# A change to a kernel

A Trainium2 kernel in Tile for eight cores. Each change is traced through the code before it is run; then its result is given, and at the end why.

## The inputs

From the reference program:

~~~python
kernel_name = 'mk_recurrent_d2_jaxref_r8_bce96d'
~~~

The reference program's inputs, by name, type and shape, before any split over the cores:

~~~text
L0_attn_x: bfloat16 [16, 256, 128]
L0_attn_w_qkv: bfloat16 [128, 384]
L0_attn_b_qkv: bfloat16 [384]
L0_attn_w_out: bfloat16 [128, 128]
L0_attn_b_out: bfloat16 [128]
L0_attn_w1_rpe: bfloat16 [1, 32]
L0_attn_b1_rpe: bfloat16 [32]
L0_attn_w2_rpe: bfloat16 [32, 16]
L0_attn_b2_rpe: bfloat16 [16]
L0_ffn_router_weight: bfloat16 [8, 128]
L0_ffn_router_bias: bfloat16 [8]
L0_ffn_gate_up_proj: bfloat16 [8, 128, 512]
L0_ffn_gate_up_bias: bfloat16 [8, 512]
L0_ffn_down_proj: bfloat16 [8, 256, 128]
L0_ffn_down_bias: bfloat16 [8, 128]
L1_attn_qk_w: bfloat16 [128, 256]
L1_attn_qk_b: bfloat16 [256]
L1_attn_v_w: bfloat16 [128, 128]
L1_attn_cproj_w: bfloat16 [128, 128]
L1_attn_resid_gain: bfloat16 [1, 16, 1, 1]
L1_attn_skip_gain: bfloat16 [1, 16, 1, 1]
L1_attn_centre_gain: bfloat16 [1, 16, 1, 1]
L1_ffn_W: bfloat16 [128, 128]
L1_ffn_b: bfloat16 [128]
L1_ffn_V_r: bfloat16 [128, 32]
L1_ffn_C: bfloat16 [128, 32]
~~~

## The kernel

This version passes the check below.

~~~python
import math
import numpy as np
import ml_dtypes
import concourse.bass as bass
from concourse import mybir
A = mybir.ActivationFunctionType
ALU = mybir.AluOpType
AX = mybir.AxisListType
BF = mybir.dt.bfloat16
F32 = mybir.dt.float32
F16 = mybir.dt.float16
F32R = mybir.dt.float32r
PSUM = bass.MemoryType.PSUM
BIG = 3.0e38
RT8 = math.sqrt(8.0)
SB2SB = True
NWARM = 11
def input_shard_spec():
    return {"L0_attn_x": (("core_a", "core_b", "hbm"), None, None)}
def _consts():
    d = 255.0 - np.arange(512, dtype=np.float64)
    rel = np.sign(d) * np.log1p(np.abs(d))
    relc = np.broadcast_to(rel.astype(np.float32), (32, 512)).copy()
    ident = np.eye(128, dtype=np.float32)
    i = np.arange(128)
    u = np.arange(224) - 96
    m_qk = np.where(u[None, :] > (i % 32)[:, None], BIG, 0.0).astype(np.float32)
    cb = np.concatenate([ident, m_qk], axis=1).astype(ml_dtypes.bfloat16)
    k = np.arange(256)
    ut = np.where(k[:, None] <= k[None, :], -1.0 / (k[None, :] + 1.0), 0.0)
    ut = ut.reshape(2, 128, 256).transpose(1, 0, 2).reshape(128, 512).astype(np.float16)
    ones_pad = np.zeros((128, 160), np.float16)
    for g in range(4):
        ones_pad[:, 40 * g:40 * g + 8] = 1.0
    ch = np.concatenate([ut, ones_pad], axis=1)
    rep = (i % 32) // 8
    msk = np.stack([np.where(rep == 1, -1.0, 0.0), np.where(rep == 2, -1.0, 0.0)], axis=1)
    iota8 = np.broadcast_to(np.arange(8, dtype=np.float32), (128, 8))
    eps = np.full((128, 1), 1e-5)
    gm = (((i % 32) // 8)[:, None] == np.arange(4)[None, :]).astype(np.float64) / -RT8
    cf = np.concatenate([ident, msk, iota8, eps, gm], axis=1).astype(np.float32)
    return relc, cb, ch, cf
def kernel(tc, ins, outs):
    nc = tc.nc
    out = outs[0]
    relc_n, cb_n, ch_n, cf_n = _consts()
    relc_d = nc.inline_tensor(relc_n, name="c_rel")
    cb_d = nc.inline_tensor(cb_n, name="c_bf")
    ch_d = nc.inline_tensor(ch_n, name="c_h")
    cf_d = nc.inline_tensor(cf_n, name="c_f")
    from contextlib import ExitStack
    ctx = ExitStack()
    W = ctx.enter_context(tc.tile_pool(name="wts", bufs=1))
    wk = ctx.enter_context(tc.tile_pool(name="work", bufs=3))
    dr = ctx.enter_context(tc.tile_pool(name="dram", bufs=1, space=bass.MemoryType.DRAM))
    pB = ctx.enter_context(tc.tile_pool(name="pB", bufs=8, space=PSUM))
    def T(shape, dt, name):
        return W.tile(shape, dt, name=name)
    def bank():
        return pB.tile([128, 512], F32, name="B")
    mm = nc.tensor.matmul
    tr = nc.tensor.transpose
    V = nc.vector
    S = nc.scalar
    G = nc.gpsimd
    ld = nc.sync.dma_start
    x = T([128, 2, 2, 128], BF, "x")
    rp = T([33, 18], BF, "rp")
    relc = T([32, 512], F32, "relc")
    cf = T([128, 143], F32, "cf")
    idf = cf[:, 0:128]
    nmq, nmk = cf[:, 128:129], cf[:, 129:130]
    iota8 = cf[:, 130:138]
    eps = cf[:, 138:139]
    gm = cf[:, 139:143]
    wqkv = T([128, 384], BF, "wqkv")
    rows = T([128, 1024], BF, "rows")
    cb = T([128, 352], BF, "cb")
    idb = cb[:, 0:128]
    m_qk = cb[:, 128:352]
    rw = T([8, 128], BF, "rw")
    gub = T([8, 512], BF, "gub")
    dnb = T([8, 128], BF, "dnb")
    gup = T([128, 8, 512], BF, "gup")
    dwn = T([128, 8, 2, 128], BF, "dwn")
    wo = T([128, 128], BF, "wo")
    qkw = T([128, 256], BF, "qkw")
    vw = T([128, 128], BF, "vw")
    cw = T([128, 128], BF, "cw")
    fw = T([128, 128], BF, "fw")
    vc = T([128, 64], BF, "vc")
    gains = T([128, 3, 16], BF, "gains")
    qkb = T([128, 2], BF, "qkb")
    qkbf = T([128, 6], F32, "qkbf")
    idh = T([128, 128], F16, "idh")
    ch = T([128, 672], F16, "ch")
    onesp = ch[:, 512:672]
    V.memset(rows[:].bitcast(F32), 0.0)
    def row(lo, n, nm):
        ld(out=rows[0:1, lo:lo + n], in_=ins[nm].rearrange("(o j) -> o j", o=1))
    ld(out=x[:], in_=ins["L0_attn_x"].rearrange("b (p c) d -> p b c d", c=2))
    ld(out=rp[0:32, 0:1], in_=ins["L0_attn_w1_rpe"].rearrange("o j -> j o"))
    ld(out=rp[0:32, 1:2], in_=ins["L0_attn_b1_rpe"].rearrange("(j o) -> j o", o=1))
    ld(out=rp[0:32, 2:18], in_=ins["L0_attn_w2_rpe"][:, :])
    ld(out=rp[32:33, 2:18], in_=ins["L0_attn_b2_rpe"].rearrange("(o j) -> o j", o=1))
    nc.scalar.dma_start(out=relc[:], in_=relc_d[:, :])
    nc.scalar.dma_start(out=cf[:], in_=cf_d[:, :])
    nc.scalar.dma_start(out=wqkv[:], in_=ins["L0_attn_w_qkv"][:, :])
    row(0, 384, "L0_attn_b_qkv")
    ld(out=cb[:], in_=cb_d[:, :])
    ld(out=rw[:], in_=ins["L0_ffn_router_weight"][:, :])
    row(896, 8, "L0_ffn_router_bias")
    ld(out=gub[:], in_=ins["L0_ffn_gate_up_bias"][:, :])
    gsrc = ins["L0_ffn_gate_up_proj"].rearrange("e d n -> d e n")
    ld(out=gup[:, 0:2], in_=gsrc[:, 0:2])
    ld(out=gup[:, 2:8], in_=gsrc[:, 2:8])
    ld(out=dnb[:], in_=ins["L0_ffn_down_bias"][:, :])
    def late_loads():
        ld(out=dwn[:], in_=ins["L0_ffn_down_proj"].rearrange("e (p c) h -> p e c h", c=2))
        ld(out=ch[:], in_=ch_d[:, :])
        ld(out=wo[:], in_=ins["L0_attn_w_out"][:, :])
        row(384, 128, "L0_attn_b_out")
        row(512, 128, "L1_ffn_b")
        ld(out=qkb[:], in_=ins["L1_attn_qk_b"].rearrange("(c p) -> p c", p=128))
        ld(out=qkw[:], in_=ins["L1_attn_qk_w"][:, :])
        ld(out=vw[:], in_=ins["L1_attn_v_w"][:, :])
        ld(out=cw[:], in_=ins["L1_attn_cproj_w"][:, :])
        ld(out=fw[:], in_=ins["L1_ffn_W"][:, :])
        ld(out=vc[:, 0:32], in_=ins["L1_ffn_V_r"][:, :])
        ld(out=vc[:, 32:64], in_=ins["L1_ffn_C"][:, :])
        for gi, nm in enumerate(["resid", "skip", "centre"]):
            ld(out=gains[:, gi],
               in_=ins["L1_attn_%s_gain" % nm].rearrange("o h a b -> o (h a b)").broadcast_to([128, 16]))
    ones = T([128, 512], BF, "ones")
    G.memset(ones[:].bitcast(F32), float(np.array([0x3f803f80], np.uint32).view(np.float32)[0]))
    zeros = T([128, 128], BF, "zeros")
    G.memset(zeros[:], 0.0)
    def heat(banks, n):
        for bk in banks:
            mm(bk[:, 0:n], zeros[:], ones[:, 0:n], start=False, stop=False, skip_group_check=True)
    def preheat(bk, n):
        for _ in range(n):
            mm(bk[:, 256:512], zeros[:], ones[:, 0:256], start=True, stop=True, skip_group_check=True)
    hr = T([33, 512], F32, "hr")
    G.memset(hr[32:33, :], 1.0)
    wq_a = T([128, 4, 4, 4, 8], BF, "wqa")
    wk_a = T([128, 4, 4, 4, 8], BF, "wka")
    bq_a = T([128, 4, 4, 4, 8], BF, "bqa")
    bk_a = T([128, 4, 4, 4, 8], BF, "bka")
    for t in (wq_a, wk_a):
        V.memset(t[:].rearrange("d g r k i -> d (g r k i)").bitcast(F32), 0.0)
    for t in (bq_a, bk_a):
        G.memset(t[:].rearrange("d g r k i -> d (g r k i)").bitcast(F32), 0.0)
    mpad = T([128, 2, 4, 2, 4, 32], BF, "mpad")
    nm1 = T([128, 2, 3, 4, 4], F32, "nm1")
    Vp = T([128, 2, 2, 4, 160], F16, "Vp")
    Vp1 = T([128, 2, 2, 4, 160], F16, "Vp1")
    phase_a = ctx.enter_context(ExitStack())
    phase_a.enter_context(tc.manual_schedule(engines={mybir.EngineType.Activation}))
    S.preload_act_table_set("natural_log_exp_and_others")
    wps = bank()
    for _ in range(NWARM):
        mm(wps[:], ones[:, 0:128], ones[:], start=True, stop=True)
    def ln_stats(b, src, st, mv):
        for c in range(2):
            V.bn_stats(st[:, b, c], src[:, b, c])
            V.bn_aggr(mv[:, b, c], st[:, b, c])
    st0 = T([128, 2, 2, 6], F32, "st0")
    mv0 = T([128, 2, 2, 2], F32, "mv0")
    rs0 = T([128, 2, 2], F32, "rs0")
    xn = T([128, 2, 2, 128], F32, "xn")
    xh = T([128, 2, 256], F16, "xh")
    xl = T([128, 2, 256], F16, "xl")
    for b in range(2):
        ln_stats(b, x, st0, mv0)
    rpf = T([33, 18], F32, "rpf")
    V.tensor_copy(rpf[0:32, 0:2], rp[0:32, 0:2])
    V.tensor_scalar(rpf[:, 2:18], rp[:, 2:18], RT8, None, ALU.mult)
    S.activation(hr[0:32, :], relc[:], A.Relu, bias=rpf[0:32, 1:2], scale=rpf[0:32, 0:1])
    gps = bank()
    mm(gps[0:16, :], rpf[:, 2:18], hr[:], start=True, stop=True)
    S.activation(rs0[:], mv0[:, :, :, 1], A.Ln, bias=eps)
    S.activation(rs0[:], rs0[:], A.Exp, scale=-0.5)
    ghl = T([16, 2, 512], BF, "ghl")
    S.activation(ghl[:, 0], gps[0:16, :], A.Copy)
    V.tensor_tensor(ghl[:, 1], gps[0:16, :], ghl[:, 0], ALU.subtract)
    hank = []
    if SB2SB:
        for g in range(4):
            w = T([128, 992], BF, "hank%d" % g)
            s = ghl[g:g + 1]
            ps_ = s.ap[0][0]
            src = bass.AP(s.tensor, s.offset, [[4 * ps_, 4], [1, 32], [1, 992]])
            ld(out=w[:], in_=src)
            hank.append(w)
    else:
        gd = dr.tile([16, 2, 512], BF, name="gd")
        ld(out=gd[:], in_=ghl[:])
        for g in range(4):
            w = T([128, 992], BF, "hank%d" % g)
            base = gd[g]
            src = bass.AP(base.tensor, base.offset, [[4096, 4], [1, 32], [1, 992]])
            ld(out=w[:], in_=src)
            hank.append(w)
    late_loads()
    for b in range(2):
        tp = bank()
        for c in range(2):
            V.tensor_scalar(xn[:, b, c], x[:, b, c], mv0[:, b, c, 0:1], rs0[:, b, c:c + 1], ALU.subtract, ALU.mult)
            tr(tp[:, c * 128:(c + 1) * 128], xn[:, b, c], idf)
        src_v = tp[:, 0:256].rearrange("d (c p) -> d c p", c=2)
        hv = xh[:, b].rearrange("d (p c) -> d c p", c=2)
        S.activation(hv, src_v, A.Copy)
        V.tensor_tensor(xl[:, b].rearrange("d (p c) -> d c p", c=2), src_v, hv, ALU.subtract)
    xh2 = xh[:].rearrange("d b t -> d (b t)")
    xl2 = xl[:].rearrange("d b t -> d (b t)")
    for rep in range(3):
        V.tensor_copy(wq_a[:, :, :, rep, :], wqkv[:, 0:128].rearrange("d (r g i) -> d g r i", r=4, g=4))
        V.tensor_copy(wk_a[:, :, :, rep, :], wqkv[:, 128:256].rearrange("d (r g i) -> d g r i", r=4, g=4))
        G.tensor_copy(bq_a[0:1, :, :, rep, :], rows[0:1, 0:128].rearrange("d (r g i) -> d g r i", r=4, g=4))
        G.tensor_copy(bk_a[0:1, :, :, rep, :], rows[0:1, 128:256].rearrange("d (r g i) -> d g r i", r=4, g=4))
    G.memset(bk_a[0:1, :, :, 3, 0:1], -1.0)
    zero32 = lambda t: G.memset(t, 0.0)
    zero32(mpad[:].rearrange("p b g t r i -> p (b g t r i)").bitcast(F32))
    zero32(Vp[:].rearrange("p b k r i -> p (b k r i)").bitcast(F32))
    zero32(Vp1[:].rearrange("p b k r i -> p (b k r i)").bitcast(F32))
    dnb2 = T([8, 128], F16, "dnb2")
    rwT = T([128, 8], BF, "rwT")
    gb = T([128, 2, 2, 8], F32, "gb")
    lg = T([128, 4, 8], F32, "lg")
    t8 = T([128, 4, 8], F32, "t8")
    ix = T([128, 4, 8], mybir.dt.uint32, "ix")
    ixf = T([128, 4, 8], F32, "ixf")
    ex = T([128, 4, 8], F32, "ex")
    sm = T([128, 4], F32, "sm")
    mk = T([128, 4, 8], F32, "mk")
    cwt = T([128, 4, 8], F32, "cwt")
    cwT = T([8, 512], F16, "cwT")
    cwb = T([128, 8, 512], F16, "cwb")
    cwd = dr.tile([8, 512], F16, name="cwd")
    def router_logits():
        tps = bank()[:].bitcast(BF)
        tr(tps[:, 0:8], rw[:], idb[0:8, 0:8])
        for k, off in enumerate([0, 256]):
            for c in range(2):
                tr(tps[:, 8 + 16 * k + 8 * c:16 + 16 * k + 8 * c], gub[:, off + c:off + 256:2], idb[0:8, 0:8])
        V.tensor_copy(rwT[:], tps[:, 0:8])
        V.tensor_scalar(gb[:, 0], tps[:, 8:24].rearrange("p (c e) -> p c e", c=2), 1.702, None, ALU.mult)
        V.tensor_scalar(gb[:, 1], tps[:, 24:40].rearrange("p (c e) -> p c e", c=2), 1.0, None, ALU.add)
        lps = bank()
        for b in range(2):
            for c in range(2):
                o = lps[:, 16 * b + 8 * c:16 * b + 8 * c + 8]
                mm(o, xh[:, b, c:256:2], rwT[:], start=True, stop=False)
                mm(o, xl[:, b, c:256:2], rwT[:], start=False, stop=False)
                mm(o, ones[:, 0:128], rows[:, 896:904], start=False, stop=True)
        V.tensor_copy(lg[:], lps[:, 0:32].rearrange("p (t e) -> p t e", t=4))
        for t in range(4):
            V.max(t8[:, t], lg[:, t])
        V.tensor_tensor(ex[:], lg[:], t8[:, :, 0:1].broadcast_to([128, 4, 8]), ALU.subtract)
        S.activation(ex[:], ex[:], A.Exp)
        for t in range(4):
            V.max_index(ix[:, t], t8[:, t], lg[:, t])
        V.tensor_copy(ixf[:], ix[:])
        for t in range(4):
            V.tensor_scalar(mk[:, t], iota8, ixf[:, t, 0:1], None, ALU.is_equal)
            V.scalar_tensor_tensor(mk[:, t], iota8, ixf[:, t, 1:2], mk[:, t], ALU.is_equal, ALU.add)
        V.tensor_reduce(out=sm[:], in_=ex[:], axis=AX.X, op=ALU.add)
        V.reciprocal(sm[:], sm[:])
        V.tensor_tensor(cwt[:], ex[:], mk[:], ALU.mult)
        V.tensor_tensor(cwt[:], cwt[:], sm[:].unsqueeze(2).broadcast_to([128, 4, 8]), ALU.mult)
    def router_bc():
        ps = bank()
        for t in range(4):
            tr(ps[0:8, 128 * t:128 * t + 128], cwt[:, t], idf)
        cv = cwT[:].rearrange("e (b p c) -> e b c p", b=2, c=2)
        V.tensor_scalar(cv, ps[0:8, :].rearrange("e (b c p) -> e b c p", b=2, c=2), 1.0 / 1.702, None, ALU.mult)
        V.tensor_scalar(dnb2[:], dnb[:], 1.702, None, ALU.mult)
        ld(out=cwd[:], in_=cwT[:])
        ld(out=cwb[:], in_=bass.AP(cwd[:].tensor, cwd[:].offset, [[0, 128], [512, 8], [1, 512]]))
    Qa = [T([128, 2, 256], F32R, "qa%d" % g) for g in range(4)]
    Ka = [T([128, 2, 256], F32R, "ka%d" % g) for g in range(4)]
    def proj(g):
        for which in range(2):
            wa, ba = (wq_a, bq_a) if which == 0 else (wk_a, bk_a)
            ps = bank()
            lw = wa[:, g].rearrange("d r k i -> d (r k i)")
            lb = ba[:, g].rearrange("d r k i -> d (r k i)")
            rev = slice(None, None, -1) if which == 0 else slice(None)
            mm(ps[:], lw, xh[:, :, rev], start=True, stop=False)
            mm(ps[:], lw, xl[:, :, rev], start=False, stop=False)
            mm(ps[:], lb, ones[:], start=False, stop=True)
            hi = wk.tile([128, 512], F32R, name="qkhi", bufs=2)
            S.activation(hi[:], ps[:], A.Copy)
            dst = (Qa if which == 0 else Ka)[g]
            V.scalar_tensor_tensor(dst[:].rearrange("p b t -> p (b t)"), hi[:].bitcast(F32), nmq if which == 0 else nmk, ps[:], ALU.mult, ALU.add)
    def vproj():
        for b in range(2):
            ps = bank()
            for kt in range(2):
                o = ps[:, 128 * kt:128 * kt + 128]
                mm(o, xh[:, b, 128 * kt:128 * kt + 128], wqkv[:, 256:384], start=True, stop=False)
                mm(o, ones[:, 0:128], rows[:, 256:384], start=False, stop=True)
            for kt in range(2):
                V.tensor_copy(
                    Vp[:, b, kt].rearrange("p r (g i) -> p r g i", g=4)[:, :, :, 0:8],
                    ps[:, 128 * kt:128 * kt + 128].rearrange("p (r g i) -> p r g i", r=4, g=4))
    def id32(r):
        return idb[32 * r:32 * r + 32, 32 * r:32 * r + 32]
    ALL = ((0, 1, 2, 3),)
    HALF = ALL
    def bias_mm(banks, g, rs):
        for a in range(2):
            for j in range(4):
                for r in rs:
                    w = hank[g][32 * r:32 * r + 32, 512 * a + 32 * j:512 * a + 32 * j + 384]
                    src = bass.AP(w.tensor, w.offset, [list(w.ap[0]), [128, 2], [1, 256]])
                    mm(banks[r][32 * j:32 * j + 32, :].rearrange("p (k t) -> p k t", k=2), id32(r), src,
                       start=False, stop=(a == 1), skip_group_check=True)
    def mask_mm(banks, mt):
        for j in range(4):
            for r in range(4):
                ps = banks[r][32 * j:32 * j + 32, 0:384]
                dst = bass.AP(ps.tensor, ps.offset, [list(ps.ap[0]), [256, 2], [1, 128]])
                src = mt[32 * r:32 * r + 32, 96 - 32 * j:224 - 32 * j].unsqueeze(1).broadcast_to([32, 2, 128])
                mm(dst, id32(r), src, start=False, stop=True, skip_group_check=True)
    bk = {}
    def p1_l0(b, g, parts=HALF):
        banks = [bank() for _ in range(4)]
        q, k = Qa[g], Ka[g]
        for rs in parts:
            for qt in range(2):
                for r in rs:
                    p0 = 32 * r
                    mm(banks[r][:, 256 * qt:256 * qt + 256], q[p0:p0 + 32, b, 128 * qt:128 * qt + 128], k[p0:p0 + 32, b, :],
                       start=(qt == 0), stop=False, skip_group_check=True)
            bias_mm(banks, g, rs)
            if b == 0 and g == 3:
                heat([banks[r] for r in rs], 512)
        bk[b, g] = banks
    def rd_l0(b, g):
        banks = bk[b, g]
        for r in range(4):
            V.tensor_reduce(out=mpad[:, b, g, :, r, 24], in_=banks[r][:].rearrange("p (t k) -> p t k", t=2), axis=AX.X, op=ALU.max)
    def pass1_l0(b, g):
        p1_l0(b, g, ALL)
        rd_l0(b, g)
    mts = {}
    def m_rows(key, mp, b, g2):
        ps = bank()[:].bitcast(BF)
        for i in range(2):
            for qt in range(2):
                tr(ps[:, 256 * i + 128 * qt:256 * i + 128 * qt + 128], mp[:, b, g2 + i, qt].rearrange("p r i -> p (r i)"), idb)
        for i in range(2):
            V.tensor_tensor(Qa[g2 + i][:, b], Qa[g2 + i][:, b].bitcast(F32), ps[:, 256 * i:256 * i + 256], ALU.add)
    pts = {}
    def qk2_l0(b, g, hot=0):
        banks = [bank() for _ in range(4)]
        q, k = Qa[g], Ka[g]
        for rs in HALF:
            for kt in range(2):
                for r in rs:
                    p0 = 32 * r
                    mm(banks[r][:, 256 * kt:256 * kt + 256], k[p0:p0 + 32, b, 128 * kt:128 * kt + 128], q[p0:p0 + 32, b, :],
                       start=(kt == 0), stop=False, skip_group_check=True)
                    if hot and kt == 0 and r < 3:
                        heat([banks[r]] * (1, 1, 3)[r], 256)
            bias_mm(banks, g, rs)
        bk["q", b, g] = banks
    def ep(key, lo=0, hi=4):
        for r in range(lo, hi):
            if r % 2 == 0:
                pt = wk.tile([128, 1024], F16, name="pt", bufs=12)
            h = pt[:, 512 * (r % 2):512 * (r % 2) + 512]
            S.activation(h, bk[key][r][:], A.Exp, scale=1.0 / RT8)
            pts.setdefault(key, []).append(h)
    def pv_l0(b, g, O):
        tiles = pts["q", b, g]
        for kt in range(2):
            for r in range(4):
                st = (g == 0 and kt == 0)
                rhs = tiles[r][:, 256 * kt:256 * kt + 256]
                mm(O[32 * r:32 * r + 32, 0:256], Vp[:, b, kt, r, 32 * g:32 * g + 32], rhs, start=st,
                   stop=(g == 3 and kt == 1), skip_group_check=True)
            for r in range(4):
                rhs = tiles[r][:, 256 * kt:256 * kt + 256]
                mm(O[32 * r:32 * r + 32, 256:512], onesp[:, 32 * g:32 * g + 32], rhs, start=False,
                   stop=(g == 3 and kt == 1), skip_group_check=True)
    OT = T([128, 2, 256], F16, "OT")
    def recip(O):
        rc = wk.tile([128, 256], F32, name="rc", bufs=2)
        S.activation(rc[:], O[:, 256:512], A.Ln)
        S.activation(rc[:], rc[:], A.Exp, scale=-1.0)
        return rc
    def rcp(O):
        return recip(O)
    def ot0(b, O, rc):
        V.tensor_tensor(OT[:, b, ::-1], O[:, 0:256], rc[:], ALU.mult)
    act = T([128, 8, 2, 512], F16, "act")
    gg = T([128, 2, 2, 128], F32, "gg")
    z7 = 7.0 * 1.702
    glu7 = z7 / (1.0 + math.exp(-z7))
    gls, ubs = {}, {}
    def moe_up(e):
        gl = wk.tile([128, 2, 512], F16, name="gl", bufs=6)
        ub = wk.tile([128, 2, 512], F16, name="ub", bufs=6)
        for c in range(2):
            ps = bank()
            mm(ps[:], gup[:, e, c:256:2], xh2, start=True, stop=True)
            S.activation(gl[:, c], ps[:], A.Silu, bias=gb[:, 0, c, e:e + 1], scale=1.702)
        for c in range(2):
            ps = bank()
            mm(ps[:], gup[:, e, 256 + c:512:2], xh2, start=True, stop=True)
            S.activation(ub[:, c], ps[:], A.Identity, bias=gb[:, 1, c, e:e + 1])
        gls[e], ubs[e] = gl, ub
    def moe_weight(e):
        gl, ub = gls[e], ubs[e]
        V.tensor_scalar(gl[:], gl[:], glu7, None, ALU.min)
        V.tensor_scalar(ub[:], ub[:], -6.0, 8.0, ALU.max, ALU.min)
        (G if e in (1, 3) else V).tensor_tensor(gl[:], gl[:], cwb[:, e].unsqueeze(1).broadcast_to([128, 2, 512]), ALU.mult)
        (G if e < 7 else V).tensor_tensor(act[:, e], ub[:], gl[:], ALU.mult)
    def sig_exp(sg):
        S.activation(sg, sg, A.Exp, scale=-1.0)
        S.activation(sg, sg, A.Ln, bias=1.0)
        S.activation(sg, sg, A.Exp, scale=-1.0)
    sg0 = [T([128, 256], F32, "sg0_%d" % b) for b in range(2)]
    Y = {}
    def moe_down(b, h):
        if h == 0:
            Y[b] = bank()
        ps = Y[b]
        if h == 0:
            for c in range(2):
                o = ps[:, 128 * c:128 * c + 128]
                mm(o, cwT[:, 256 * b + c:256 * b + 256:2], dnb2[:], start=(c == 0), stop=False, skip_group_check=True)
        for e in range(4 * h, 4 * h + 4):
            for c in range(2):
                o = ps[:, 128 * c:128 * c + 128]
                for ci in range(2):
                    mm(o, act[:, e, ci, 256 * b + c:256 * b + 256:2], dwn[:, e, ci], start=False,
                       stop=(e == 7 and ci == 1), skip_group_check=True)
    def moe_y(b):
        V.tensor_copy(gg[:, b].rearrange("p c d -> p (c d)"), Y[b][:, 0:256])
        V.tensor_scalar(sg0[b][:], gg[:, b].rearrange("p c d -> p (c d)"), -44.0, None, ALU.max)
    def gate_mul(b):
        f = gg[:, b].rearrange("p c d -> p (c d)")
        V.tensor_tensor(f, f, sg0[b][:], ALU.mult)
    x1 = T([128, 2, 2, 128], F32, "x1")
    def resid_pe(b, n=0):
        ps = bank()
        preheat(ps, n)
        for c in range(2):
            o = ps[:, 128 * c:128 * c + 128]
            mm(o, OT[:, b, c:256:2], wo[:], start=True, stop=False)
            mm(o, ones[:, 0:128], rows[:, 384:512], start=False, stop=True)
        return ps
    def resid_v(b, ps):
        t = wk.tile([128, 2, 128], F32, name="r0")
        V.tensor_tensor(t[:], gg[:, b], ps[:, 0:256].rearrange("p (c d) -> p c d", c=2), ALU.mult)
        V.tensor_tensor(x1[:, b], t[:], x[:, b], ALU.add)
        ln_stats(b, x1, st1, mv1)
    vct = T([32, 256], BF, "vct")
    vsk = T([128, 2, 128], F16, "vsk")
    weff = T([128, 128], BF, "weff")
    def l1_weights():
        V.tensor_copy(qkbf[:, 0:2], qkb[:])
        V.tensor_scalar(qkbf[:, 2:6], gm, qkbf[:, 1:2], None, ALU.mult)
        G.tensor_copy(idh[:], idf)
        vct_ps = bank()[:].bitcast(BF)
        tr(vct_ps[0:32, 0:128], vc[:, 0:32], idb)
        tr(vct_ps[0:32, 128:256], vc[:, 32:64], idb)
        V.tensor_copy(vct[:], vct_ps[0:32, 0:256])
        we_ps = bank()
        mm(we_ps[:, 0:128], fw[:], idb, start=True, stop=False)
        mm(we_ps[:, 0:128], vct[:, 0:128], vct[:, 128:256], start=False, stop=True)
        for i in range(2):
            G.tensor_tensor(vsk[:, i].rearrange("p (h i) -> p h i", i=8), vw[:].rearrange("p (h i) -> p h i", i=8),
                            gains[:, 1 + i].unsqueeze(2).broadcast_to([128, 16, 8]), ALU.mult)
        V.tensor_copy(weff[:], we_ps[:, 0:128])
    zh = T([128, 2, 256], F16, "zh")
    QK1 = [T([128, 5, 256], F32R, "qk1_%d" % b) for b in range(2)]
    Vs1 = T([128, 2, 2, 128], F16, "Vs1")
    g1 = T([128, 2, 2, 128], F32, "g1")
    st1 = T([128, 2, 2, 6], F32, "st1")
    mv1 = T([128, 2, 2, 2], F32, "mv1")
    rs1 = T([128, 2, 2], F32, "rs1")
    zn = T([128, 2, 2, 128], F16, "zn")
    def rs_a(b):
        S.activation(rs1[:, b], mv1[:, b, :, 1], A.Ln, bias=eps)
        S.activation(rs1[:, b], rs1[:, b], A.Exp, scale=-0.5)
    def zn_v(b):
        for c in range(2):
            V.tensor_scalar(zn[:, b, c], x1[:, b, c], mv1[:, b, c, 0:1], rs1[:, b, c:c + 1], ALU.subtract, ALU.mult)
    def zt_pe(b, n=0):
        tp = bank()
        preheat(tp, n)
        tp = tp[:].bitcast(F16)
        for c in range(2):
            tr(tp[:, c * 128:(c + 1) * 128], zn[:, b, c], idh[:])
        return tp
    def zh_v(b, tp):
        V.tensor_copy(zh[:, b].rearrange("d (p c) -> d c p", c=2), tp[:, 0:256].rearrange("d (c p) -> d c p", c=2))
    def qk1_pe(b, two=False, n=0):
        ps = bank()
        if two:
            pa = bank()
            for _ in range(n):
                mm(pa[:, 0:256], zeros[:], ones[:, 0:256], start=True, stop=True, skip_group_check=True)
        mm(ps[:, 0:256], qkw[:, 0:128], zh[:, b], start=True, stop=True)
        mm(ps[:, 256:512], qkw[:, 128:256], zh[:, b], start=True, stop=True)
        if not two:
            return ps
        mm(pa[:, 256:512], qkw[:, 128:256], zh[:, b], start=True, stop=True)
        return ps, pa
    def qk1_v(b, ps, i):
        if i == 0:
            V.tensor_scalar(QK1[b][:, 0], ps[:, 0:256], qkbf[:, 0:1], None, ALU.add)
        else:
            V.tensor_scalar(QK1[b][:, i], ps[:, 256:512], qkbf[:, 1:2], gm[:, i - 1:i], ALU.add, ALU.mult)
    def qk1_a(b, ps, i):
        if i == 0:
            S.activation(QK1[b][:, 0], ps[:, 0:256], A.Identity, bias=qkbf[:, 0:1])
        else:
            S.activation(QK1[b][:, i], ps[:, 256:512], A.Identity, bias=qkbf[:, 1 + i:2 + i], scale=gm[:, i - 1:i])
    def v_pe(b):
        ps = bank()
        for kt in range(2):
            zk = zh[:, b, 128 * kt:128 * kt + 128]
            mm(ps[:, 128 * kt:128 * kt + 128], zk, vw[:], start=True, stop=True)
            mm(ps[:, 256 + 128 * kt:384 + 128 * kt], zk, vsk[:, 1], start=True, stop=True)
        return ps
    def v_v(b, ps):
        for kt in range(2):
            V.tensor_tensor(
                Vp1[:, b, kt].rearrange("p r (g i) -> p r g i", g=4)[:, :, :, 0:8],
                ps[:, 128 * kt:128 * kt + 128].rearrange("p (r g i) -> p r g i", r=4, g=4),
                gains[:, 0].rearrange("p (r g) -> p r g", r=4).unsqueeze(3).broadcast_to([128, 4, 4, 8]), ALU.mult)
        S.activation(Vs1[:, b].rearrange("p k d -> p (k d)"), ps[:, 256:512], A.Copy)
    sk = T([128, 2, 256], F16, "sk")
    def skip_pe(b):
        ps = bank()
        mm(ps[:, 0:256], Vs1[:, b, 0], ch[:, 0:256], start=True, stop=False)
        mm(ps[:, 0:256], Vs1[:, b, 1], ch[:, 256:512], start=False, stop=False)
        mm(ps[:, 0:256], vsk[:, 0], zh[:, b], start=False, stop=True)
        return ps
    def skip_a(b, ps):
        S.activation(sk[:, b], ps[:, 0:256], A.Copy)
    sg1 = T([128, 512], F32, "sg1")
    g1f = g1[:].rearrange("p b c d -> p (b c d)")
    def gate_pe():
        ps = bank()
        for b in range(2):
            for c in range(2):
                o = ps[:, 256 * b + 128 * c:256 * b + 128 * c + 128]
                mm(o, zh[:, b, c:256:2], weff[:], start=True, stop=False)
                mm(o, ones[:, 0:128], rows[:, 512:640], start=False, stop=True)
        return ps
    def gate_v(ps):
        S.activation(g1f, ps[:], A.Copy)
    def gate_max():
        V.tensor_scalar(sg1[:], g1f, -44.0, None, ALU.max)
    def diag(bk, j, u):
        v = bk[32 * j:32 * j + 32, :]
        if u == 0:
            return v.rearrange("p (n t) -> p n t", t=128)
        return v.rearrange("p (n k t) -> p n k t", k=2, t=128)[:, :, 1]
    def mask_l1(banks, mt, u, rs):
        for j in range(4):
            for r in rs:
                src = mt[32 * r:32 * r + 32, 96 - 32 * j:224 - 32 * j].unsqueeze(1).broadcast_to([32, 4 if u == 0 else 2, 128])
                mm(diag(banks[r], j, u), id32(r), src, start=False, stop=True, skip_group_check=True)
    def p1_l1(b, u, rs):
        banks = {r: bank() for r in rs}
        q, k = QK1[b][:, 0], QK1[b]
        for r in rs:
            p0 = 32 * r
            if u == 0:
                mm(banks[r][:].rearrange("p (g t) -> p g t", g=4), q[p0:p0 + 32, 0:128], k[p0:p0 + 32, 1:5, 0:128],
                   start=True, stop=False, skip_group_check=True)
            else:
                mm(banks[r][:].rearrange("p (g t) -> p g t", g=2), q[p0:p0 + 32, 128:256], k[p0:p0 + 32, 2 * u - 1:2 * u + 1, :],
                   start=True, stop=False, skip_group_check=True)
        mask_l1(banks, m_qk, u, rs)
        bk.setdefault((1, b, u), {}).update(banks)
    def rd_l1(b, u, lo=0, hi=4):
        banks = bk[1, b, u]
        n = 4 if u == 0 else 2
        for r in range(lo, hi):
            V.tensor_reduce(out=nm1[:, b, u, r, 0:n], in_=banks[r][:].rearrange("p (g t) -> p g t", g=n), axis=AX.X, op=ALU.min)
    Pq = {}
    def ep1(b, u, lo=0, hi=4):
        banks = bk[1, b, u]
        n = 4 if u == 0 else 2
        w = 512 // n
        for r in range(lo, hi):
            p = wk.tile([128, 512], F16, name="pq", bufs=8)
            for i in range(n):
                S.activation(p[:, w * i:w * i + w], banks[r][:, w * i:w * i + w], A.Exp, scale=-1.0, bias=nm1[:, b, u, r, i:i + 1])
            Pq[b, u, r] = p
    def tp1(b, u, h, n=0):
        ps = bank()
        preheat(ps, n)
        ps = ps[:].bitcast(F16)
        for i in range(2):
            for k in range(4):
                c = 512 * i + 128 * k
                tr(ps[:, c:c + 128], Pq[b, u, 2 * h + i][:, 128 * k:128 * k + 128], idh[:])
        return ps
    def cp1(b, u, h, ps, eng):
        pt = wk.tile([128, 1024], F16, name="pt", bufs=12)
        if eng == 0:
            V.tensor_copy(pt[:], ps)
        else:
            S.activation(pt[:], ps, A.Copy)
        pts.setdefault(("q1", b, u), []).extend([pt[:, 0:512], pt[:, 512:1024]])
    def pv_l1(b, u, O):
        tiles = pts["q1", b, u]
        q0 = 0 if u == 0 else 128
        for n in range(4):
            g, kt = (n, 0) if u == 0 else (2 * u - 2 + n // 2, n % 2)
            for r in range(4):
                rhs = tiles[r][:, 128 * n:128 * n + 128]
                mm(O[32 * r:32 * r + 32, q0:q0 + 128], Vp1[:, b, kt, r, 32 * g:32 * g + 32], rhs, start=(u == 0 and n == 0),
                   stop=False, skip_group_check=True)
            for r in range(4):
                rhs = tiles[r][:, 128 * n:128 * n + 128]
                mm(O[32 * r:32 * r + 32, 256 + q0:384 + q0], onesp[:, 32 * g:32 * g + 32], rhs, start=False,
                   stop=(u == 2 and n == 3), skip_group_check=True)
    x2 = T([128, 2, 256], BF, "x2")
    every = [T([128, 8, 256], BF, "every%d" % b) for b in range(2)]
    def o1_v(b, O, rc):
        o1 = wk.tile([128, 256], F16, name="o1", bufs=2)
        V.tensor_tensor(o1[:], O[:, 0:256], rc[:], ALU.mult)
        return o1
    def out0(b):
        ps = bank()
        for c in range(2):
            mm(ps[:, 128 * c:128 * c + 128], sk[:, b, c:256:2], cw[:], start=(c == 0), stop=False, skip_group_check=True)
        return ps
    def out1(b, ps, o1):
        for c in range(2):
            mm(ps[:, 128 * c:128 * c + 128], o1[:, c:256:2], cw[:], start=False, stop=(c == 1), skip_group_check=True)
    def fin_v(b, ps):
        t = wk.tile([128, 256], F32, name="fin", bufs=2)
        V.tensor_tensor(t[:], ps[:, 0:256], g1[:, b].rearrange("p c d -> p (c d)"), ALU.mult)
        V.tensor_tensor(x2[:, b], t[:], x1[:, b].rearrange("p c d -> p (c d)"), ALU.add)
    def gather(b):
        with tc.collective(replica_groups=[list(range(8))], shared_outs=[every[b][:]], sems=1) as cc:
            (recv,) = cc.sems
            cc.remote_dma_broadcast_einops(every[b][:], x2[:, b], remote_sem=recv, repeat="R p f -> S p R f")
            cc.wait_inc(recv, 16, acquire=[every[b][:]])
        ld(out=out[b:16:2].rearrange("r (p c) d -> p r (c d)", c=2), in_=every[b][:])
    proj(0)
    router_logits()
    S.preload_act_table_set("silu_and_others")
    pass1_l0(0, 0)
    proj(1)
    moe_up(0)
    router_bc()
    moe_up(1)
    pass1_l0(0, 1)
    proj(2)
    moe_up(2)
    moe_weight(0)
    moe_up(3)
    pass1_l0(0, 2)
    proj(3)
    moe_up(4)
    moe_weight(1)
    moe_weight(2)
    moe_up(5)
    pass1_l0(0, 3)
    m_rows(0, mpad, 0, 0)
    moe_weight(3)
    moe_weight(4)
    moe_up(6)
    vproj()
    m_rows(0, mpad, 0, 2)
    moe_up(7)
    pre = S.preload_act_table_set("natural_log_exp_and_others")
    phase_a.close()
    ctx.enter_context(tc.issue_after(pre.ins))
    l1_weights()
    ET = mybir.EngineType
    ctx.enter_context(tc.manual_schedule(engines={ET.PE, ET.DVE, ET.Activation}))
    Q0 = lambda b, g: ("q", b, g)
    Q1 = lambda b, u: ("q1", b, u)
    qk2_l0(0, 0)
    p1_l0(1, 0)
    ep(Q0(0, 0))
    rd_l0(1, 0)
    qk2_l0(0, 1, 2)
    moe_weight(5)
    ep(Q0(0, 1))
    p1_l0(1, 1)
    rd_l0(1, 1)
    moe_weight(6)
    qk2_l0(0, 2)
    ep(Q0(0, 2))
    p1_l0(1, 2)
    rd_l0(1, 2)
    qk2_l0(0, 3)
    m_rows(0, mpad, 1, 0)
    moe_weight(7)
    ep(Q0(0, 3))
    p1_l0(1, 3)
    rd_l0(1, 3)
    qk2_l0(1, 0)
    ep(Q0(1, 0))
    O0 = bank()
    pv_l0(0, 0, O0)
    pv_l0(0, 1, O0)
    moe_down(0, 0)
    m_rows(0, mpad, 1, 2)
    qk2_l0(1, 1)
    moe_down(0, 1)
    moe_y(0)
    pv_l0(0, 2, O0)
    pv_l0(0, 3, O0)
    ep(Q0(1, 1))
    sig_exp(sg0[0][:])
    rc = rcp(O0)
    gate_mul(0)
    ot0(0, O0, rc)
    qk2_l0(1, 2)
    rps = resid_pe(0)
    O1 = bank()
    pv_l0(1, 0, O1)
    resid_v(0, rps)
    ep(Q0(1, 2))
    qk2_l0(1, 3)
    moe_down(1, 0)
    rs_a(0)
    zn_v(0)
    tp = zt_pe(0)
    zh_v(0, tp)
    pv_l0(1, 1, O1)
    kps, kpa = qk1_pe(0, True)
    ep(Q0(1, 3))
    qk1_v(0, kps, 0)
    qk1_v(0, kps, 1)
    qk1_v(0, kps, 2)
    qk1_a(0, kpa, 3)
    qk1_a(0, kpa, 4)
    moe_down(1, 1)
    moe_y(1)
    pv_l0(1, 2, O1)
    H = [(b, u, h) for b in range(2) for u in range(3) for h in range(2)]
    def p(k):
        b, u, h = H[k]
        p1_l1(b, u, (2 * h, 2 * h + 1))
    def R(k):
        b, u, h = H[k]
        rd_l1(b, u, 2 * h, 2 * h + 2)
    def E(k):
        b, u, h = H[k]
        ep1(b, u, 2 * h, 2 * h + 2)
    Tb = {}
    def Tr(k, n=0):
        Tb[k] = tp1(*H[k], n)
    def C(k, eng=None):
        cp1(*H[k], Tb[k], k % 2 if eng is None else eng)
    p(0)
    pv_l0(1, 3, O1)
    sig_exp(sg0[1][:])
    rc = rcp(O1)
    R(0)
    gate_mul(1)
    ot0(1, O1, rc)
    p(1)
    rps = resid_pe(1)
    E(0)
    R(1)
    resid_v(1, rps)
    p(2)
    rs_a(1)
    E(1)
    R(2)
    zn_v(1)
    Tr(0)
    tp = zt_pe(1, 2)
    zh_v(1, tp)
    C(0)
    kps, kpa = qk1_pe(1, True, 0)
    E(2)
    qk1_v(1, kps, 0)
    qk1_v(1, kps, 1)
    Tr(1)
    p(3)
    R(3)
    qk1_a(1, kpa, 2)
    C(1)
    qk1_a(1, kpa, 3)
    qk1_a(1, kpa, 4)
    for k in range(3, 12):
        if k < 11:
            p(k + 1)
        Tr(k - 1)
        E(k)
        if k < 11:
            R(k + 1)
        C(k - 1)
        if k == 4:
            vps0 = v_pe(0)
            v_v(0, vps0)
        if k == 5:
            vps1 = v_pe(1)
            v_v(1, vps1)
        if k == 6:
            gps1 = gate_pe()
            gate_v(gps1)
            gate_max()
        if k == 7:
            O0 = bank()
            pv_l1(0, 0, O0)
            sig_exp(sg1[:])
        if k == 8:
            pv_l1(0, 1, O0)
        if k == 9:
            pv_l1(0, 2, O0)
            rc = rcp(O0)
            V.tensor_tensor(g1f, g1f, sg1[:], ALU.mult)
            o1 = o1_v(0, O0, rc)
            sps0 = skip_pe(0)
            V.tensor_copy(sk[:, 0], sps0[:, 0:256])
        if k == 10:
            ops = out0(0)
            out1(0, ops, o1)
            fin_v(0, ops)
            gather(0)
            sps1 = skip_pe(1)
            V.tensor_copy(sk[:, 1], sps1[:, 0:256])
            O1 = bank()
            pv_l1(1, 0, O1)
    Tr(11)
    pv_l1(1, 1, O1)
    C(11, 0)
    ops = out0(1)
    pv_l1(1, 2, O1)
    rc = rcp(O1)
    o1 = o1_v(1, O1, rc)
    out1(1, ops, o1)
    fin_v(1, ops)
    gather(1)
    ctx.close()
~~~

## The check

Each version is built for the chip and then run in the instruction-level simulator with its race detector on. The run must end, and the outputs must be finite and agree with the reference within bounds. A version can fail by a data race, a semaphore race, a deadlock, NaN or inf, wrong values, a read of memory that it has not written, or a refusal by the build. The simulator fills memory that was never written with NaN and refuses most reads of bytes that still belong to an earlier tile. Tile gives a tile its slot at its first write; tiles of one tag take their slots in the order in which the code first writes them, while other ready work may be reordered; a deadlock over slots is found when the kernel is built.

## Change 1, to the kernel above

~~~diff
--- before.py
+++ after.py
@@ -152,7 +152,8 @@
     for t in (bq_a, bk_a):
         G.memset(t[:].rearrange("d g r k i -> d (g r k i)").bitcast(F32), 0.0)
     mpad = T([128, 2, 4, 2, 4, 32], BF, "mpad")
-    nm1 = T([128, 2, 3, 4, 4], F32, "nm1")
+    nm1 = T([128, 2, 3, 4, 4], F32R, "nm1")
+    idr = T([128, 128], F32R, "idr")
     Vp = T([128, 2, 2, 4, 160], F16, "Vp")
     Vp1 = T([128, 2, 2, 4, 160], F16, "Vp1")
     phase_a = ctx.enter_context(ExitStack())
@@ -466,6 +467,7 @@
         V.tensor_copy(qkbf[:, 0:2], qkb[:])
         V.tensor_scalar(qkbf[:, 2:6], gm, qkbf[:, 1:2], None, ALU.mult)
         G.tensor_copy(idh[:], idf)
+        G.tensor_scalar(idr[:], idf, -1.0, None, ALU.mult)
         vct_ps = bank()[:].bitcast(BF)
         tr(vct_ps[0:32, 0:128], vc[:, 0:32], idb)
         tr(vct_ps[0:32, 128:256], vc[:, 32:64], idb)
@@ -587,15 +589,17 @@
         n = 4 if u == 0 else 2
         for r in range(lo, hi):
             V.tensor_reduce(out=nm1[:, b, u, r, 0:n], in_=banks[r][:].rearrange("p (g t) -> p g t", g=n), axis=AX.X, op=ALU.min)
+    def nm_pe(b, u, lo, hi):
+        n = 4 if u == 0 else 2
+        for r in range(lo, hi):
+            mm(bk[1, b, u][r][:].rearrange("p (g t) -> p g t", g=n), idr[:], nm1[:, b, u, r, 0:n].unsqueeze(2).broadcast_to([128, n, 512 // n]),
+               start=False, stop=True, skip_group_check=True)
     Pq = {}
     def ep1(b, u, lo=0, hi=4):
         banks = bk[1, b, u]
-        n = 4 if u == 0 else 2
-        w = 512 // n
         for r in range(lo, hi):
             p = wk.tile([128, 512], F16, name="pq", bufs=8)
-            for i in range(n):
-                S.activation(p[:, w * i:w * i + w], banks[r][:, w * i:w * i + w], A.Exp, scale=-1.0, bias=nm1[:, b, u, r, i:i + 1])
+            S.activation(p[:], banks[r][:], A.Exp, scale=-1.0)
             Pq[b, u, r] = p
     def tp1(b, u, h, n=0):
         ps = bank()
@@ -755,6 +759,9 @@
     def E(k):
         b, u, h = H[k]
         ep1(b, u, 2 * h, 2 * h + 2)
+    def N(k):
+        b, u, h = H[k]
+        nm_pe(b, u, 2 * h, 2 * h + 2)
     Tb = {}
     def Tr(k, n=0):
         Tb[k] = tp1(*H[k], n)
@@ -768,33 +775,37 @@
     gate_mul(1)
     ot0(1, O1, rc)
     p(1)
+    N(0)
     rps = resid_pe(1)
     E(0)
     R(1)
+    p(2)
+    N(1)
     resid_v(1, rps)
-    p(2)
     rs_a(1)
     E(1)
+    Tr(0)
     R(2)
     zn_v(1)
-    Tr(0)
     tp = zt_pe(1, 2)
     zh_v(1, tp)
     C(0)
+    N(2)
     kps, kpa = qk1_pe(1, True, 0)
     E(2)
     qk1_v(1, kps, 0)
     qk1_v(1, kps, 1)
-    Tr(1)
     p(3)
     R(3)
     qk1_a(1, kpa, 2)
+    Tr(1)
     C(1)
     qk1_a(1, kpa, 3)
     qk1_a(1, kpa, 4)
     for k in range(3, 12):
         if k < 11:
             p(k + 1)
+        N(k)
         Tr(k - 1)
         E(k)
         if k < 11:
~~~

### Trace

**Step 1. Hunks in order.**
- (1) `nm1` changes from F32 to F32R. New `idr`, [128, 128] F32R, in pool `wts`.
- (2) `l1_weights` gains `G.tensor_scalar(idr[:], idf, -1.0, None, ALU.mult)`.
- (3) New `nm_pe` accumulates `idr` × broadcast `nm1` into score banks `bk[1, b, u][r]`. `ep1` drops its per-segment bias and makes one 512-wide Exp per bank.
- (4) New `N(k)` calls `nm_pe` for H[k].
- (5) `N(0)` to `N(2)` are inserted. `p(2)` moves ahead of `resid_v(1, rps)`, `Tr(0)` ahead of `R(2)`, and `Tr(1)` behind `p(3)`. The loop gains `N(k)`.

**Step 2. Sign and algebra.** Is the shift the old one? `gm` carries -1/RT8, so a bank holds -s, with BIG at masked keys. `rd_l1` takes `ALU.min`, so nm1 = -max s. Before: exp(-bank + nm1). Now `idr` is -I, the matmul gives `idr.T @ nm1` = -nm1 per row, and the bank becomes bank - nm1. `scale=-1.0` then gives exp(-bank + nm1), which is the same. Rounding of nm1 in F32R multiplies numerator and denominator of one row by the same factor, and the division by the ones columns cancels it.

**Step 3. Finiteness.** Could a contraction over 128 rows mix BIG into other rows? The moving operand is nm1, not the bank. Every causal row has an unmasked key: for u=0, query t sees key t in each of four 128-wide segments; for u=1 and 2, each 256-wide segment includes keys 0 to 127. All nm1 values read are therefore ordinary, and the zero products stay zero. Masked bank entries remain near 3e38 and exponentiate to 0. No NaN arises.

**Step 4. Written bytes and shapes.** For u=0, n=4: the reduce writes `nm1[:, b, u, r, 0:4]`, and the matmul reads that broadcast to [128, 4, 128]. For u=1 or 2, n=2: it writes 0:2 and reads [128, 2, 256]. The output views match at 512 fp32 columns, exactly one bank. The never-written elements 2:4 are not touched. `idr` is written whole, from `cf`, before `N(0)` in code, so the dependency from Pool to PE is tracked.

**Step 5. PSUM accumulation.** Does `start=False` add, or overwrite? `p1_l1` issues one matmul per bank with `start=True` over all 128 partitions and 512 columns. That sets every bit, and the mask matmuls with `start=False` leave them set. The Trainium skill's PSUM page says a matmul without `first_mm` adds where the bit is set, that a DVE read changes no bit, and that `last_mm` has no effect. The earlier `stop=True` does not close anything, and `skip_group_check=True` is given.

The same page warns of row tiles colliding in one bank. The mask uses row group 32r, while `nm_pe` uses all 128 rows. `nm_pe` needs nm1, the reduce needs the finished mask, so these writes are separated by a completed DVE instruction. The bank write after the reduce, and the Exp after the matmul, are tracked dependences on one tile.

**Step 6. Operand legality.** Both matmul operands are F32R, as in the Q1/K1 products. `idr` goes SBUF to SBUF on GpSimd, with no PSUM operand. The reduce reads one PSUM tensor and writes a 4-byte SBUF element; it is a min, with no summing, so precision of accumulation is not at stake. The moving operand has innermost step 0. The Trainium skill does not say that F32R forbids this. Its pages describe an operand as `step_elem`/`num_elem` pairs after the partition dim, and [128, n, w] fits that form. This remains a residual doubt, with no line showing a refusal.

**Step 7. Space.** Is there room for `idr`? Bytes per partition, small tiles rounded to 32:
- from `x` through `zeros`, 25760;
- `hr` through `hank`, including padded weights, `mpad`, `nm1`, both V pads and first-layer norms, 35200, running 60960;
- router tiles, `cwT` and `cwb`, 10560, running 71520;
- Qa and Ka 16384, OT 1024, act 16384, gg, sg0 and x1 6144, running 111456;
- second-layer tiles through `sg1`, 19872, running 131328;
- x2 and every, 9216, running 140544;
- work pool: qkhi 4096, pt 24576, rc 2048, gl 12288, ub 12288, r0 3072, pq 8192, o1 1024, fin 2048, sum 69632, running 210176.

With 512 for `idr` the total is 210688. The usable space is about 212,800, leaving about 2,100 bytes, so it fits.

**Step 8. Pairing of R, N and E.** `R(0)` precedes `N(0)` and `E(0)`. `R(1)`, `p(2)`, `N(1)`, `E(1)` come next. `R(2)` precedes `N(2)`, then `E(2)`. `R(3)` precedes the loop, where trip 3 runs `p(4)`, `N(3)`, `Tr(2)`, `E(3)`, `R(4)`. Trip 7 uses R(7) emitted in trip 6. Trip 11 makes no p or R, and `N(11)` uses R(11) from trip 10. All twelve half-units get one shift, between reduce and Exp.

**Step 9. Queue cycles.** PE, DVE and Activation are held in code order. Could PE wait on a DVE instruction that itself waits on later PE? `N(0)` waits on `R(0)`, behind only earlier work. `N(1)` waits on `R(1)`, which sits before `resid_v(1)` on DVE and behind `ot0(1)`, whose inputs are already issued. `Tr(0)` waits on `E(0)`. `N(2)` stands behind `tp` on PE; `R(2)` precedes `zn_v` on DVE. `Tr(1)` waits on `E(1)`; `C(1)` on Activation follows it. In the loop, `N(k)` waits on `R(k)` from the preceding trip. Every edge points backward in the code.

**Step 10. Slots of tag B (8).** `nm_pe` takes none. Around the move, first writes run p(0), p(1), rps, p(2), Tr(0), tp, kps, kpa, p(3), Tr(1). At p(2), E(0) has been emitted, so p(1) and rps are live: 3, rising to 5. At Tr(0), E(1) has been emitted: rps's last reader is behind too, so p(2) plus Tr(0) makes 3, tp makes 4. At p(3), kps, kpa and p(3) are live after E(2): 4, and Tr(1) makes 5. Trip 8 holds p(8), p(9), Tr(7) and O0: 6. Trip 10 peaks no higher. Each needed release lies in earlier code, so no slot cycle forms.

**Step 11. Tags pq and pt.** E and C keep their order. At Tr(0), pq holds E(0) and E(1), four of 8 buffers; later trips hold at most four. The moved `Tr(1)` reads tiles written by `E(1)`, still before `C(1)`.

**Step 12. Weighing.** The riskiest new access is the `start=False` write into a bank already reduced. It closes on `start=True` across the whole bank in `p1_l1` and on the nm1 dependency. The remaining doubt is a build refusal of the step-0 F32R moving operand, which no printed line supports. The forecast is that it passes.

Verdict before the run: it passes the check (chance of passing: 82 in 100).

### Result

The version passed the check.

## Why change 1 passed

A near version produced NaN or inf:

~~~text
concourse.bass_interp.WorkerFailure: Worker process crashed during simulation: 1 (exit code 1), 2 (exit code 1), 3 (exit code 1), 4 (exit code 1), 5 (exit code 1), 6 (exit code 1), 7 (exit code 1), 8 (exit code 1)
Worker 1 raised bass_rust.NonfiniteError: dt.float32@B_1637_set:[[512, 128], [1, 512]]_acted has 31237 nonfinite elements, 47.66387939453125%
(The other workers' errors are in this exception's `raised`, and on stderr.)
~~~

From that version to this one:

~~~diff
--- before.py
+++ after.py
@@ -468,5 +468,5 @@
         V.tensor_scalar(qkbf[:, 2:6], gm, qkbf[:, 1:2], None, ALU.mult)
         G.tensor_copy(idh[:], idf)
-        G.tensor_copy(idr[:], idf)
+        G.tensor_scalar(idr[:], idf, -1.0, None, ALU.mult)
         vct_ps = bank()[:].bitcast(BF)
         tr(vct_ps[0:32, 0:128], vc[:, 0:32], idb)
~~~

The easiest break was the sign of the shift. `gm` carries -1/RT8, so a score bank holds -s, and `rd_l1` with `ALU.min` stores nm1 = -max s. `nm_pe` adds `idr.T @ nm1` to the bank, and `ep1` applies `scale=-1.0` with no bias.

With `G.tensor_scalar(idr[:], idf, -1.0, None, ALU.mult)` the bank becomes -s + max s, so Exp sees s - max s, never above zero apart from rounding.

The near version wrote `G.tensor_copy(idr[:], idf)`. Its bank became -s - max s, and Exp saw s + max s: the row maximum was added instead of removed. The message names a `B` bank's `_acted` value with 31237 nonfinite elements, 47.66 % of 128 × 512. Masked keys still give exp of about -3e38, which is 0. For u = 0 the causal mask leaves 33024 of 65536 positions, so that count fits mostly unmasked entries overflowing. The message does not say which bank or u; that reading is likely.

The addition itself holds because `p1_l1` starts each whole bank with `start=True`; the Trainium skill's PSUM page says a later matmul without `first_mm` then adds, and DVE reads change no bits. The deciding rule, the sign, comes from the code; the message, with its nonfinite activated bank, fits the overflow.

The trace in hindsight. Step 2 decided it: it carried the minus sign from `gm` through `ALU.min` and `idr` to `scale=-1.0`. Step 5 closed the accumulation by `start=True` over the whole bank.

Only step 10 has a false count. At `p(3)` it still holds kps live, but kps's two readers, `qk1_v(1, kps, 0)` and `qk1_v(1, kps, 1)`, stand before `p(3)`, so kpa and p(3) make 3 and `Tr(1)` makes 4, not 4 and 5. The overcount is on the safe side of 8 slots and changes nothing. The space total recounts to 210688 of about 212,800 bytes, and the bank counts of 5 at `p(2)` and 6 in trip 8 recount as stated.

Step 6 left open whether the build takes an F32R moving operand whose inner step is 0. The result settles that for the build and the simulator; a run on a chip is not run. Nothing rested on left-out lines.

To carry over. When a softmax shift moves from an activation's bias into a matmul accumulated before a negative `scale`, carry the sign of the stored extreme, of the identity and of the scale through to the exponent.
